# A change to a kernel

A Trainium2 kernel in Tile for eight cores. Each change is traced through the code before it is run; then its result is given, and at the end why.

## The inputs

From the reference program:

~~~python
kernel_name = 'mk_decoder_preln_d1_seqx_r4_4657a9'
~~~

The reference program's inputs, by name, type and shape, before any split over the cores:

~~~text
x: bfloat16 [8, 256, 512]
ctx_2048: bfloat16 [8, 256, 512]
L0_attn_in_proj_w: bfloat16 [10272, 512]
L0_attn_conv_w: bfloat16 [6144, 1, 4]
L0_attn_conv_b: bfloat16 [6144]
L0_attn_dt_bias: bfloat16 [32]
L0_attn_A_log: bfloat16 [32]
L0_attn_D: bfloat16 [32]
L0_attn_norm_w: bfloat16 [4096]
L0_attn_out_proj_w: bfloat16 [512, 4096]
L0_ffn_gate_up_proj: bfloat16 [4, 512, 1024]
L0_ffn_down_proj: bfloat16 [4, 512, 512]
~~~

## The kernel

This version passes the check below.

~~~python
import numpy as np
from contextlib import ExitStack
import concourse.bass as bass
import concourse.tile as tile
from concourse import mybir
ALL = ("core_a", "core_b", "hbm")
F32 = mybir.dt.float32
BF = mybir.dt.bfloat16
ACT = mybir.ActivationFunctionType
OP = mybir.AluOpType
AX = mybir.AxisListType
def input_shard_spec():
    return {"x": (ALL, None, None), "ctx_2048": (ALL, None, None)}
def _consts():
    ident = np.eye(128, dtype=np.float32)
    U = np.triu(np.ones((128, 128), np.float32))
    am = np.zeros((128, 128), np.float32)
    bm = np.zeros((128, 128), np.float32)
    for k in range(32):
        for i in range(4):
            am[96 + k, 4 * k + i] = 2.0 ** (30 * i)
            bm[96 + k, 4 * k + i] = -(2.0 ** (-14 - 30 * i))
        bm[96 + k, : 4 * k] = -(2.0**20)
    P = np.zeros((128, 128), np.float32)
    for tok in range(128):
        P[tok, (tok % 4) * 32 + tok // 4] = 1
    sel = np.zeros((128, 32), np.float32)
    for k in range(96):
        sel[k, k % 32] = 1
    bo = np.kron(np.eye(4), np.ones((32, 32))).astype(np.float32)
    mm = np.zeros((128, 4, 4), np.float32)
    for i in range(80):
        if i % 64 < 16:
            mm[i, (i % 64) // 4, i % 4] = 1
    return np.concatenate([ident, U, np.ones((128, 128), np.float32), bm, P, sel, bo, mm.reshape(128, 16), am], 1)
def kernel(tc, ins, outs):
    nc = tc.nc
    out = outs[0]
    x, ctx = ins["x"], ins["ctx_2048"]
    w_in, conv_w, conv_b = ins["L0_attn_in_proj_w"], ins["L0_attn_conv_w"], ins["L0_attn_conv_b"]
    w_out = ins["L0_attn_out_proj_w"]
    gup, dwn = ins["L0_ffn_gate_up_proj"], ins["L0_ffn_down_proj"]
    cnp = _consts()
    CW = cnp.shape[1]
    cd = nc.inline_tensor(cnp.astype(mybir.dt.np(BF)), name="kconst")
    V, S, G, T = nc.vector, nc.scalar, nc.gpsimd, nc.tensor
    with ExitStack() as st:
        cp = st.enter_context(tc.sbuf_pool(name="const", bufs=1))
        ps = st.enter_context(tc.psum_pool(name="ps", bufs=1))
        def bank(tag, bufs, shape, dt=F32, name=None):
            return ps.tile(shape, dt, name=name or tag, tag=tag, bufs=bufs)
        ET = mybir.EngineType
        st.enter_context(tc.manual_schedule(engines={ET.SP, ET.PE, ET.DVE, ET.Activation, ET.Pool}))
        def load_w(r0, R):
            w = wp.tile([128, 4, R], BF, name="w%d" % R, tag="w%d" % R, bufs=(1 if R == 32 else NW))
            nc.sync.dma_start_transpose(out=w[:], in_=w_in[r0 : r0 + R, :])
            return w
        NW = 8
        x_sb = cp.tile([128, 2, 512], BF, name="x_sb")
        S.dma_start(out=x_sb[:], in_=x[0].rearrange("(t p) e -> p t e", p=128))
        cst = cp.tile([128, CW], BF, name="cst")
        S.dma_start(out=cst[:], in_=cd[:, :])
        prm = cp.tile([48, 768], BF, name="prm")
        G.memset(prm[:, 640:768], 0.0)
        rows = cp.tile([128, 96], BF, name="rows")
        ctx_sb = cp.tile([128, 2, 512], BF, name="ctx_sb")
        wk = st.enter_context(tc.sbuf_pool(name="wk", bufs=1))
        wp = st.enter_context(tc.sbuf_pool(name="wst", bufs=1))
        wdt = load_w(10240, 32)
        nc.sync.dma_start(out=prm[:, 0:512], in_=conv_w.rearrange("(j p) o k -> j (p o k)", p=128))
        nc.sync.dma_start(out=prm[:, 512:640], in_=conv_b.rearrange("(j p) -> j p", p=128))
        nc.sync.dma_start(out=prm[0:32, 640:768], in_=ins["L0_attn_norm_w"].rearrange("(j p) -> j p", p=128))
        wbc = [load_w(8192, 512)]
        for i, n in enumerate(["L0_attn_dt_bias", "L0_attn_A_log", "L0_attn_D"]):
            nc.sync.dma_start(out=rows[:, 32 * i : 32 * i + 32], in_=ins[n][:].partition_broadcast(128))
        wbc += [load_w(8192 + 512 * i, 512) for i in range(1, 4)]
        wX, wZ, Wo = [], [], []
        for i in range(8):
            wX.append(load_w(4096 + 512 * i, 512))
            wZ.append(load_w(512 * i, 512))
            if i in (0, 2, 4, 7):
                j = min(i // 2, 3)
                wo = wp.tile([128, 8, 512], BF, name="wo", tag="wo", bufs=3)
                Wo.append(wo)
                nc.sync.dma_start_transpose(out=wo[:], in_=w_out[:, 1024 * j : 1024 * j + 1024])
            if i == 1:
                nc.sync.dma_start(out=ctx_sb[:], in_=ctx[0].rearrange("(t p) e -> p t e", p=128))
        gu, dn = [], []
        for hf in range(2):
            for e in range(4):
                w = wp.tile([128, 4, 512], BF, name="wgu", tag="w512", bufs=NW)
                nc.sync.dma_start(out=w[:], in_=gup[e].rearrange("(k p) f -> p k f", p=128)[:, :, 512 * hf : 512 * hf + 512])
                gu.append(w)
        for q in range(2):
            w = wp.tile([128, 8, 512], BF, name="wo", tag="wo", bufs=3)
            for e in range(2):
                nc.sync.dma_start(out=w[:, 4 * e : 4 * e + 4, :], in_=dwn[2 * q + e].rearrange("(k p) f -> p k f", p=128))
                dn.append(w[:, 4 * e : 4 * e + 4, :])
        ident = cst[:, 0:128]
        Ub = cst[:, 128:384]
        ones_bf = cst[:, 256:384]
        bmask = cst[:, 384:512]
        perm = cst[:, 512:640]
        sel = cst[:, 640:672]
        bones = cst[:, 672:800]
        mm = cst[:, 800:816].rearrange("p (j m) -> p j m", j=4)
        amask = cst[:, 816:944]
        S.preload_act_table_set("natural_log_exp_and_others")
        mhalf = cp.tile([128, 2], F32, name="mhalf")
        V.memset(mhalf[:], -0.5)
        xnT = cp.tile([128, 4, 256], BF, name="xnT")
        prT = cp.tile([128, 6, 48], F32, name="prT")
        ndt = cp.tile([128, 2, 32], F32, name="ndt")
        c96 = cp.tile([128, 384], BF, name="c96")
        selm = cp.tile([128, 32, 128], BF, name="selm")
        ctxT = cp.tile([128, 4, 8, 33], BF, name="ctxT")
        cA = [[cp.tile([128, 512], BF, name="cA%d%d" % (t, u)) for u in range(2)] for t in range(2)]
        qz = [cp.tile([128, 512], BF, name="qz%d" % hh) for hh in range(8)]
        mxr = cp.tile([128, 2, 128], BF, name="mxr")
        kmx = cp.tile([128, 2], F32, name="kmx")
        P = [cp.tile([128, 4, 512], BF, name="P%d" % i) for i in range(2)]
        rf = cp.tile([128, 96], F32, name="rf")
        x1 = [cp.tile([128, 512], F32, name="x1_%d" % t) for t in range(2)]
        x2 = [cp.tile([128, 512], F32, name="x2_%d" % t) for t in range(2)]
        qn = [cp.tile([128, 512], BF, name="qn%d" % t) for t in range(2)]
        flag = cp.tile([1, 2], mybir.dt.int32, name="flag")
        GE = (ET.PE, ET.DVE)
        SC = float(1.0 / np.sqrt(np.float32(32.0)))
        pa = st.enter_context(tc.sbuf_pool(name="pa", bufs=1))
        BC = pa.tile([128, 16, 256], BF, name="BC")
        CBm = pa.tile([128, 8, 384], BF, name="CBm")
        def stats(src, mv, sp):
            stt = sp.tile([128, 6], F32, name="lnst", tag="lnst", bufs=2)
            V.bn_stats(stt[:], src)
            V.bn_aggr(mv, stt[:])
        def rsq(var, n, mul, eps, sp):
            tmp = sp.tile([128, n], F32, name="rst%d" % n, tag="rst%d" % n, bufs=2)
            rs = sp.tile([128, n], F32, name="rsv%d" % n, tag="rsv%d" % n, bufs=2)
            V.tensor_scalar(tmp[:], var, mul, eps, OP.mult, OP.add)
            G.tensor_tensor(rs[:], tmp[:], mhalf[:, 0:n], OP.pow)
            return rs
        zps = []
        for i in range(4):
            zp = pa.tile([128, 2, 260], BF, name="zp%d" % i)
            G.memset(zp[:, :, 0:4], 0.0)
            zps.append(zp)
        xn = pa.tile([128, 2, 512], BF, name="xn")
        mv = pa.tile([128, 2, 2], F32, name="l1mv")
        for t in range(2):
            stats(x_sb[:, t, :], mv[:, t, :], pa)
        rs = rsq(mv[:, :, 1], 2, 1.0, 1e-5, pa)
        Uf = pa.tile([128, 256], F32, name="Uf")
        V.tensor_copy(Uf[:], Ub)
        for t in range(2):
            V.tensor_scalar(xn[:, t, :], x_sb[:, t, :], mv[:, t, 0:1], rs[:, t : t + 1], OP.subtract, OP.mult)
        tpp = bank("b", 3, [128, 6, 48], BF)
        for k in range(4):
            T.transpose(tpp[:, k, :], prm[:, 0:512].rearrange("j (p k) -> j p k", k=4)[:, :, k], ident[0:48, 0:48])
        T.transpose(tpp[:, 4, :], prm[:, 512:640], ident[0:48, 0:48])
        T.transpose(tpp[:, 5, :], prm[:, 640:768], ident[0:48, 0:48])
        for t in range(2):
            tp = bank("c", 2, [128, 4, 128], BF)
            for k in range(4):
                T.transpose(tp[:, k, :], xn[:, t, 128 * k : 128 * k + 128], ident)
            if t == 0:
                V.tensor_copy(xnT[:, :, 0:128], tp[:])
            else:
                V.tensor_copy(xnT[:, :, 128:256], tp[:])
        V.tensor_copy(prT[:], tpp[:])
        V.tensor_copy(rf[:], rows[:])
        f = lambda n, sh: pa.tile(sh, F32, name=n, bufs=1)
        eA = f("eA", [128, 32])
        S.activation(eA[:], rf[:, 32:64], ACT.Exp)
        def diag(blk, n):
            dg = pa.tile([128, n, 128], BF, name="dg", tag="dg%d" % n, bufs=4)
            G.affine_select(out=dg[:], in_=prT[:, 0:n, blk : blk + 1].to_broadcast([128, n, 128]),
                            compare_op=OP.is_equal, fill=0.0, base=0, pattern=[[0, n], [-1, 128]], channel_multiplier=1)
            return dg
        def mk_DI(g):
            d = pa.tile([128, 4, 128], BF, name="DIg", tag="DIg", bufs=L + 1)
            for i in range(4):
                h = 4 * g + i
                G.affine_select(out=d[:, i, :], in_=rf[:, 64 + h : 65 + h].to_broadcast([128, 128]),
                                compare_op=OP.is_equal, fill=0.0, base=0, pattern=[[-1, 128]], channel_multiplier=1)
            return d
        def mk_sel(q):
            G.tensor_copy(selm[0:96, 8 * q : 8 * q + 8], sel[0:96, 8 * q : 8 * q + 8, None].to_broadcast([96, 8, 128]))
            G.tensor_copy(selm[96:128, 8 * q : 8 * q + 8], amask[96:128, None, :].to_broadcast([32, 8, 128]))
        dps = bank("c", 2, [128, 2, 32])
        for t in range(2):
            for k in range(4):
                T.matmul(dps[:, t, :], xnT[:, k, 128 * t : 128 * t + 128], wdt[:, k, :], start=(k == 0), stop=(k == 3))
        v = f("v", [128, 2, 32])
        V.tensor_tensor(v[:], dps[:], rf[:, None, 0:32].to_broadcast([128, 2, 32]), OP.add)
        av_ = f("av", [128, 2, 32])
        V.scalar_tensor_tensor(av_[:], v[:], -1.0, v[:], OP.mult, OP.max)
        ev = f("ev", [128, 2, 32])
        S.activation(ev[:], av_[:], ACT.Exp, scale=-1.0)
        lg = f("lg1", [128, 2, 32])
        S.activation(lg[:], ev[:], ACT.Ln, bias=1.0)
        dt_f = f("dtf", [128, 2, 32])
        V.scalar_tensor_tensor(dt_f[:], v[:], 0.0, lg[:], OP.max, OP.add)
        dcl = f("dcl", [128, 2, 32])
        V.tensor_scalar(dcl[:], dt_f[:], 1e-37, None, OP.max)
        ldt = f("ldt", [128, 2, 32])
        S.activation(ldt[:], dcl[:], ACT.Ln)
        a3 = f("a3", [128, 2, 3, 32])
        for t in range(2):
            V.scalar_tensor_tensor(a3[:, t], dt_f[:, t : t + 1, :].to_broadcast([128, 3, 32]), -1.0,
                                   eA[:, None, :].to_broadcast([128, 3, 32]), OP.mult, OP.mult)
        def cums():
            cc = bank("c", 2, [128, 2, 32])
            T.matmul(cc[:, 0, :], Uf[:, 0:128], a3[:, 0, 0, :], start=True, stop=True)
            T.matmul(cc[:, 1, :], Uf[:, 0:128], a3[:, 1, 0, :], start=True, stop=False)
            T.matmul(cc[:, 1, :], Uf[:, 128:256], a3[:, 0, 0, :], start=False, stop=True)
            cr = bank("c", 2, [96, 256])
            a3m = a3[:].rearrange("p t r h -> p t (r h)")
            T.matmul(cr[:], a3m[:, 0, :], Uf[:], start=True, stop=False)
            T.matmul(cr[:, 128:256], a3m[:, 1, :], Uf[:, 0:128], start=False, stop=True)
            V.tensor_tensor(ndt[:], ldt[:], cc[:], OP.subtract)
            H = pa.tile([96, 256], BF, name="cH", bufs=1)
            V.tensor_copy(H[:], cr[:])
            R1 = pa.tile([96, 256], F32, name="cR1", bufs=1)
            V.tensor_tensor(R1[:], cr[:], H[:], OP.subtract)
            V.tensor_copy(c96[0:32, 0:256], H[0:32, :])
            M1 = pa.tile([96, 256], BF, name="cM1", bufs=1)
            V.tensor_copy(M1[:], R1[:])
            V.tensor_tensor(R1[:], R1[:], M1[:], OP.subtract)
            V.tensor_copy(c96[32:64, 0:256], M1[32:64, :])
            V.tensor_copy(c96[64:96, 0:256], R1[64:96, :])
            V.tensor_copy(c96[0:96, 256:384], c96[0:96, 128:256])
        L = 4
        zi = [0]
        def proj(w, pr):
            p = bank("a", 3, [128, 2, 256])
            for b in range(2):
                c0 = (2 * pr + b) * 128
                for k in range(4):
                    T.matmul(p[:, b, :], w[:, k, c0 : c0 + 128], xnT[:, k, :], start=(k == 0), stop=(k == 3))
            return p
        def zpad(p):
            zp = zps[zi[0] % 4]
            zi[0] += 1
            S.copy(zp[:, :, 4:260], p[:])
            return zp
        def dconv(zp, blk0):
            acc = pa.tile([128, 2, 256], BF, name="cacc", tag="cacc", bufs=2)
            for b in range(2):
                blk = blk0 + b
                V.tensor_scalar(acc[:, b, :], zp[:, b, 4:260], prT[:, 3, blk : blk + 1], prT[:, 4, blk : blk + 1], OP.mult, OP.add)
            for k in (2, 1, 0):
                for b in range(2):
                    blk = blk0 + b
                    V.scalar_tensor_tensor(acc[:, b, :], zp[:, b, k + 1 : k + 257], prT[:, k, blk : blk + 1], acc[:, b, :], OP.mult, OP.add)
            return acc
        def bc_pe(i, zp, dgs):
            cv = bank("b", 3, [128, 2, 256])
            for b in range(2):
                for k in range(4):
                    T.matmul(cv[:, b, :], dgs[b][:, k, :], zp[:, b, k + 1 : k + 257], start=(k == 0), stop=(k == 3))
            return cv
        def bc_pe_silu(i, cv):
            for b in range(2):
                blk = 2 * i + b
                S.activation(BC[:, blk, :], cv[:, b, :], ACT.Silu, bias=prT[:, 4, 32 + blk : 33 + blk])
        def x_pe(zp, dgs):
            cv = bank("b", 3, [128, 2, 2, 128], name="xcv")
            for b in range(2):
                for t in range(2):
                    for k in range(4):
                        T.matmul(cv[:, t, b, :], zp[:, b, 128 * t + k + 1 : 128 * t + k + 129], dgs[b][:, k, :], start=(k == 0), stop=False)
                    T.matmul(cv[:, t, b, :], ones_bf, dgs[b][:, 4, :], start=False, stop=True)
            return cv
        def x_tr(acc):
            cv = bank("b", 3, [128, 2, 2, 128], BF, name="xtr")
            for b in range(2):
                for t in range(2):
                    T.transpose(cv[:, t, b, :], acc[:, b, 128 * t : 128 * t + 128], ident)
            return cv
        Xs, zs, Ds, Es, ys, hs = {}, {}, {}, {}, {}, {}
        def bc_exp(g, t):
            h0 = 4 * g
            E = Es[g, t] = pa.tile([128, 4, 128 + 128 * t], BF, name="E%d" % t, tag="E%d" % t, bufs=2)
            if t == 0:
                bc = bank("a", 3, [128, 4, 128])
                for i in range(4):
                    T.matmul(bc[:, i, :], selm[:, h0 + i, :], c96[:, 0:128], start=True, stop=True)
                for i in range(4):
                    S.activation(E[:, i, :], bc[:, i, :], ACT.Exp, bias=ndt[:, 0, h0 + i : h0 + i + 1])
                return
            for j in range(2):
                bc = bank("a", 3, [128, 2, 256])
                for i in range(2):
                    T.matmul(bc[:, i, :], selm[:, h0 + 2 * j + i, :], c96[:, 128:384], start=True, stop=True)
                for i in range(2):
                    h = h0 + 2 * j + i
                    for s in range(2):
                        S.activation(E[:, 2 * j + i, 128 * s : 128 * s + 128], bc[:, i, 128 * s : 128 * s + 128], ACT.Exp, bias=ndt[:, s, h : h + 1])
        def emul(g, t):
            E, g0 = Es[g, t], 4 * (g % 2)
            if t == 0:
                V.tensor_tensor(E[:], E[:], CBm[:, g0 : g0 + 4, 0:128], OP.mult)
                V.tensor_tensor(E[:], E[:], Ds[g][:], OP.add)
                return
            for j in range(2):
                V.tensor_tensor(E[:, 2 * j : 2 * j + 2, :], E[:, 2 * j : 2 * j + 2, :], CBm[:, g0 + 2 * j : g0 + 2 * j + 2, 128:384], OP.mult)
            V.tensor_tensor(E[:, :, 128:256], E[:, :, 128:256], Ds[g][:], OP.add)
        def y_mm(g, t):
            E = Es.pop((g, t))
            y = ys[g, t] = bank("b", 3, [128, 4, 128], name="y")
            for i in range(4):
                for s in range(t + 1):
                    T.matmul(y[:, i, :], Xs[g][:, s, i, :], E[:, i, 128 * s : 128 * s + 128], start=(s == 0), stop=(s == t))
        def gate(g, t, eng=None):
            hT = pa.tile([128, 4, 128], BF, name="hT", tag="hT", bufs=4)
            V.tensor_tensor(hT[:], ys.pop((g, t))[:], zs[g][:, :, 128 * t : 128 * t + 128], OP.mult)
            h2 = pa.tile([128, 4, 128], BF, name="h2", tag="h2", bufs=2)
            (eng or G).tensor_tensor(h2[:], hT[:], hT[:], OP.mult)
            hs[g, t] = (hT, h2)
        def outp(g, t):
            op = bank("c", 2, [128, 512], name="op")
            for i in range(4):
                T.matmul(op[:], hs[g, t][0][:, i, :], Wo[g // 2][:, (4 * g + i) % 8, :], start=(i == 0), stop=(i == 3))
            return op
        def sumsq(l):
            ss = bank("b", 3, [128, len(l)], name="ss")
            for n, (g, t) in enumerate(l):
                h2 = hs.pop((g, t))[1]
                for i in range(4):
                    T.matmul(ss[:, n : n + 1], h2[:, i, :], ones_bf[:, 0:1], start=(i == 0), stop=(i == 3))
            return rsq(ss[:], len(l), 1.0 / 512, 1e-6, pa)
        def acc_x1(g, t, op, rs):
            V.scalar_tensor_tensor(x1[t][:], op[:], rs, x_sb[:, t, :] if g == 0 else x1[t][:], OP.mult, OP.add)
        def cb_mm(g):
            cb = bank("c", 2, [128, 384], name="cb")
            T.matmul(cb[:, 0:256], BC[:, g, 0:128], BC[:, 8 + g, :], start=True, stop=True)
            T.matmul(cb[:, 256:384], BC[:, g, 128:256], BC[:, 8 + g, 128:256], start=True, stop=True)
            V.tensor_copy(CBm[:, g, :], cb[:])
        def mk_dgs(i):
            dgs[i] = [diag(32 + 2 * i, 4), diag(33 + 2 * i, 4)]
        DV = (1, 3)
        dgs, zp, cv = {}, {}, {}
        mk_dgs(0)
        mk_dgs(2)
        zp[0] = zpad(proj(wbc[0], 0))
        zp[1] = zpad(proj(wbc[0], 1))
        a1 = dconv(zp[1], 34)
        cums()
        zp[2] = zpad(proj(wbc[1], 0))
        cv[0] = bc_pe(0, zp[0], dgs[0])
        bc_pe_silu(0, cv[0])
        mk_dgs(4)
        zp[3] = zpad(proj(wbc[1], 1))
        S.activation(BC[:, 2:4, :], a1[:], ACT.Silu)
        cv[2] = bc_pe(2, zp[2], dgs[2])
        bc_pe_silu(2, cv[2])
        mk_dgs(5)
        a3_ = dconv(zp[3], 38)
        zp[4] = zpad(proj(wbc[2], 0))
        zp[5] = zpad(proj(wbc[2], 1))
        mk_dgs(6)
        cv[4] = bc_pe(4, zp[4], dgs[4])
        bc_pe_silu(4, cv[4])
        zp[6] = zpad(proj(wbc[3], 0))
        S.activation(BC[:, 6:8, :], a3_[:], ACT.Silu)
        cv[5] = bc_pe(5, zp[5], dgs[5])
        bc_pe_silu(5, cv[5])
        mk_dgs(7)
        zp[7] = zpad(proj(wbc[3], 1))
        cb_mm(0)
        cb_mm(1)
        cv[6] = bc_pe(6, zp[6], dgs[6])
        bc_pe_silu(6, cv[6])
        xd = {0: [diag(0, 5), diag(1, 5)]}
        G.memset(c96[96:128, 128:256], 0.0)
        G.tensor_copy(c96[96:128, 0:128], bmask[96:128, :])
        G.tensor_copy(c96[96:128, 256:384], bmask[96:128, :])
        mk_sel(0)
        z0 = zpad(proj(wX[0], 0))
        cb_mm(2)
        cb_mm(3)
        cv[7] = bc_pe(7, zp[7], dgs[7])
        bc_pe_silu(7, cv[7])
        def attn_consts(t):
            G.tensor_copy(cA[t][0][0:64, :], ctx_sb[0:64, t, :])
            G.memset(cA[t][0][64:128, :], -1.0)
            G.tensor_copy(cA[t][1][64:128, :], ctx_sb[64:128, t, :])
            G.memset(cA[t][1][0:64, :], -1.0)
        k2s = {}
        def attn_ctx(t):
            tp = bank("c", 2, [128, 4, 128], BF)
            for k in range(4):
                T.transpose(tp[:, k, :], ctx_sb[:, t, 128 * k : 128 * k + 128], ident)
            V.tensor_copy(ctxT[:, :, 4 * t : 4 * t + 4, 0:32], tp[:].rearrange("p k (h c) -> p k h c", h=4))
            k2s[t] = pa.tile([128, 512], BF, name="k2", tag="k2", bufs=1)
            V.tensor_tensor(k2s[t][:], ctx_sb[:, t, :], ctx_sb[:, t, :], OP.mult)
        def attn_kb(t):
            kb = bank("c", 2, [128, 512], name="kb")
            T.matmul(kb[:], bones, k2s[t][:], start=True, stop=True)
            V.tensor_reduce(kmx[:, t : t + 1], kb[:], AX.X, OP.max)
        Ds[0] = mk_DI(0)
        for g in range(8):
            todo = [(g - lag, t) for t, lag in ((0, 1), (1, L)) if g - lag >= 0]
            Xs[g] = pa.tile([128, 2, 4, 128], BF, name="Xg", tag="Xg", bufs=L + 1)
            zs[g] = pa.tile([128, 4, 256], BF, name="zg", tag="zg", bufs=L + 1)
            if g > 0:
                z0 = zpad(proj(wX[g], 0))
            z1 = zpad(proj(wX[g], 1))
            acc = dconv(z1, 4 * g + 2)
            bc_exp(g, 0)
            if g + 1 - L >= 0:
                bc_exp(g + 1 - L, 1)
            if g == 0:
                cb_mm(4)
                cb_mm(5)
            for w in todo:
                y_mm(*w)
            cv0 = x_pe(z0, xd.pop(g))
            for w in todo:
                gate(*w)
            pz0 = proj(wZ[g], 0)
            S.activation(Xs[g][:, :, 0:2, :], cv0[:], ACT.Silu)
            S.activation(zs[g][:, 0:2, :], pz0[:], ACT.Silu)
            if g == 0:
                cb_mm(6)
                cb_mm(7)
            pz1 = proj(wZ[g], 1)
            S.activation(zs[g][:, 2:4, :], pz1[:], ACT.Silu)
            ops = []
            if todo:
                ops.append(outp(*todo[0]))
            cv1 = x_tr(acc)
            S.activation(Xs[g][:, :, 2:4, :], cv1[:], ACT.Silu)
            if len(todo) > 1:
                ops.append(outp(*todo[1]))
            emul(g, 0)
            if g + 1 - L >= 0:
                emul(g + 1 - L, 1)
            for j in range(4 * g, 4 * g + 4):
                V.tensor_scalar(Wo[j // 8][:, j % 8, :], Wo[j // 8][:, j % 8, :], prT[:, 5, j : j + 1], None, OP.mult)
            if todo:
                rs = sumsq(todo)
                for n, (gg, t) in enumerate(todo):
                    acc_x1(gg, t, ops[n], rs[:, n : n + 1])
            if g < 7:
                xd[g + 1] = [diag(4 * g + 4, 5), diag(4 * g + 5, 5)]
                Ds[g + 1] = mk_DI(g + 1)
            if g in (0, 2, 4):
                mk_sel(g // 2 + 1)
            if g == 1:
                G.memset(mxr[:], 0.0)
                V.memset(ctxT[:, :, :, 32:33], 1.0)
                for hh in range(8):
                    V.memset(qz[hh][:], 0.0)
            if g in (3, 5):
                attn_consts((g - 3) // 2)
                attn_ctx((g - 3) // 2)
            if g in (4, 6):
                attn_kb((g - 4) // 2)
        TMAX = float(32.0 * 75.0 * 75.0)
        oks, ons, fst = {}, {}, {}
        def ln_a(src, key):
            m = wk.tile([128, 2], F32, name="lnmv", tag="lnmv", bufs=2)
            stats(src, m[:], wk)
            fst[key] = (m, rsq(m[:, 1:2], 1, 1.0, 1e-5, wk))
        def ln_b(src, dst, key):
            m, r = fst.pop(key)
            V.tensor_scalar(dst, src, m[:, 0:1], r[:], OP.subtract, OP.mult)
        def q_apply(t):
            ln_b(x1[t][:], qn[t][:], ("q", t))
            q2 = wk.tile([128, 512], BF, name="q2", tag="q2", bufs=1)
            V.tensor_tensor(q2[:], qn[t][:], qn[t][:], OP.mult)
            for j in range(4):
                V.tensor_copy(qz[4 * t + j][32 * j : 32 * j + 32, :], qn[t][32 * j : 32 * j + 32, :])
            return q2
        def q_bound(t, q2):
            qb = bank("c", 2, [128, 512], name="qb")
            T.matmul(qb[:], bones, q2[:], start=True, stop=True)
            qmx = wk.tile([128, 1], F32, name="qmx", tag="qmx", bufs=2)
            V.tensor_reduce(qmx[:], qb[:], AX.X, OP.max)
            oks[t] = wk.tile([128, 1], BF, name="ok", tag="ok", bufs=2)
            V.tensor_scalar(oks[t][:], qmx[:], kmx[:, t : t + 1], TMAX, OP.mult, OP.is_le)
        def q_flag(t):
            fl = bank("c", 2, [1, 1], name="fl")
            T.matmul(fl[:], oks[t][:], ones_bf[:, 0:1], start=True, stop=True)
            V.tensor_copy(flag[:, t : t + 1], fl[:])
        def guard(t):
            v = nc.values_load(flag[0:1, t : t + 1], engines=GE, min_val=0, max_val=128)
            with tc.If(v < 128, preferred_fallthrough_block=False):
                row_max(t)
        def logits(t, j):
            Pj = P[j % 2]
            for n in range(4):
                lt = bank("a", 3, [128, 512], name="lt")
                T.matmul(lt[:], cA[t][j // 2][:, 128 * n : 128 * n + 128], qz[4 * t + j][:], start=True, stop=True)
                S.activation(Pj[:, n, :], lt[:], ACT.Exp, scale=SC)
        def av(t, j):
            hh, Pj = 4 * t + j, P[j % 2]
            if j == 0:
                ons[t] = wk.tile([128, 4, 4, 32], BF, name="on", tag="on", bufs=2)
            ov = bank("b", 3, [128, 4, 33], name="ov")
            for m in range(4):
                for n in range(4):
                    T.matmul(ov[:, m, :], Pj[:, n, 128 * m : 128 * m + 128], ctxT[:, n, hh, :], start=(n == 0), stop=(n == 3))
            rd = wk.tile([128, 4], F32, name="rd", tag="rd", bufs=2)
            V.reciprocal(rd[:], ov[:, :, 32])
            V.tensor_tensor(ons[t][:, :, j, :], ov[:, :, 0:32], rd[:, :, None].to_broadcast([128, 4, 32]), OP.mult)
        def fin(t):
            at = bank("b", 3, [128, 4, 128], name="at")
            for m in range(4):
                T.matmul(at[:, m, :], ons[t][:, m].rearrange("p j c -> p (j c)"), ident, start=True, stop=True)
            V.tensor_tensor(x2[t][:], at[:].rearrange("p a b -> p (a b)"), x1[t][:], OP.add)
        def row_max(t):
            for j in range(4):
                for m in range(4):
                    lg = bank("a", 3, [128, 512], name="lgf")
                    T.matmul(lg[:], qz[4 * t + j][:, 128 * m : 128 * m + 128], cA[t][j // 2][:], start=True, stop=True)
                    c = 4 * j + m
                    V.tensor_reduce(mxr[:, t, c : c + 1], lg[:], AX.X, OP.max)
            V.tensor_copy(mxr[:, t, 64:80], mxr[:, t, 0:16])
            mT = bank("b", 3, [80, 128], BF, name="mT")
            T.transpose(mT[:], mxr[:, t, 0:80], ident)
            for j in range(4):
                r0 = 64 if j // 2 == 0 else 0
                V.tensor_tensor(qz[4 * t + j][r0 : r0 + 16, :].rearrange("p (a b) -> p a b", a=4),
                                mT[r0 : r0 + 16, None, :].to_broadcast([16, 4, 128]),
                                mm[r0 : r0 + 16, j, :, None].to_broadcast([16, 4, 128]), OP.mult)
        F = {}
        def f_x2b(t):
            F["x2b", t] = wk.tile([128, 512], BF, name="x2b", tag="x2b", bufs=2)
            G.tensor_copy(F["x2b", t][:], x2[t][:])
        def f_tr(t):
            tp = bank("b", 3, [128, 4, 128], BF, name="tpx")
            for k in range(4):
                T.transpose(tp[:, k, :], F["xf", t][:, 128 * k : 128 * k + 128], perm)
            F["xfT", t] = wk.tile([128, 4, 128], BF, name="xfT", tag="xfT", bufs=2)
            V.tensor_copy(F["xfT", t][:], tp[:])
        def f_xf(t):
            F["xf", t] = wk.tile([128, 512], BF, name="xf", tag="xf", bufs=2)
            ln_b(x2[t][:], F["xf", t][:], ("f", t))
        def f_gu(t, hf):
            pg = F["pg", t, hf] = bank("c", 2, [128, 512], name="pg")
            for k in range(4):
                for e in range(4):
                    T.matmul(pg[32 * e : 32 * e + 32, :], F["xfT", t][:, k, 32 * e : 32 * e + 32],
                             gu[4 * hf + e][:, k, :], start=(k == 0), stop=(k == 3), tile_position=(0, 32 * e))
            if hf == 0:
                F["th", t] = wk.tile([128, 512], F32, name="th", tag="th", bufs=1)
                S.activation(F["th", t][:], pg[:], ACT.Tanh, scale=0.5)
        def f_act1(t):
            th = F["th", t]
            V.scalar_tensor_tensor(th[:], th[:], 1.0, F["pg", t, 0][:], OP.add, OP.mult)
        def f_act2(t):
            F["it", t] = wk.tile([128, 512], BF, name="it", tag="it", bufs=1)
            V.scalar_tensor_tensor(F["it", t][:], F["th", t][:], 0.5, F["pg", t, 1][:], OP.mult, OP.mult)
        def f_tr2(t):
            tp = bank("b", 3, [128, 4, 128], BF, name="tpi")
            for k in range(4):
                T.transpose(tp[:, k, :], F["it", t][:, 128 * k : 128 * k + 128], ident)
            F["iT", t] = wk.tile([128, 4, 128], BF, name="iT", tag="iT", bufs=1)
            V.tensor_copy(F["iT", t][:], tp[:])
        def f_dn(t):
            o = bank("b", 3, [128, 512], name="o")
            T.matmul(o[:], perm, F["x2b", t][:], start=True, stop=False, skip_group_check=True)
            for k in range(4):
                for e in range(4):
                    T.matmul(o[32 * e : 32 * e + 32, :], F["iT", t][:, k, 32 * e : 32 * e + 32], dn[e][:, k, :],
                             start=False, stop=(k == 3), skip_group_check=True, tile_position=(0, 32 * e))
            V.tensor_copy(mine[t][:], o[:])
        mine = [wk.tile([128, 512], BF, name="mine%d" % t) for t in range(2)]
        eb = {}
        eb1 = wk.tile([128, 8, 512], BF, name="eb1")
        def gather(t):
            eb[t] = wp.tile([128, 8, 512], BF, name="wo", tag="wo", bufs=3) if t == 0 else eb1
            with tc.collective(replica_groups=[list(range(8))], shared_outs=[eb[t][:]], sems=1) as c:
                (recv,) = c.sems
                c.remote_dma_broadcast_einops(eb[t][:], mine[t][:], remote_sem=recv, repeat="R p f -> S p R f")
                c.wait_inc(recv, 16, acquire=[eb[t][:]])
            for e in range(4):
                eng = nc.sync if e % 2 == 0 else nc.scalar
                eng.dma_start(out=out.rearrange("r (t g e) h -> t e g r h", t=2, e=4)[t, e],
                              in_=eb[t][32 * e : 32 * e + 32, :, :])
        def op1(g, t):
            op = outp(g, t)
            rs = sumsq([(g, t)])
            acc_x1(g, t, op, rs[:])
        y_mm(7, 0)
        y_mm(4, 1)
        gate(7, 0)
        bc_exp(5, 1)
        gate(4, 1)
        op1(7, 0)
        ln_a(x1[0][:], ("q", 0))
        emul(5, 1)
        op1(4, 1)
        bc_exp(6, 1)
        y_mm(5, 1)
        gate(5, 1)
        q2 = q_apply(0)
        emul(6, 1)
        op1(5, 1)
        q_bound(0, q2)
        bc_exp(7, 1)
        y_mm(6, 1)
        gate(6, 1)
        q_flag(0)
        emul(7, 1)
        op1(6, 1)
        guard(0)
        logits(0, 0)
        y_mm(7, 1)
        gate(7, 1)
        logits(0, 1)
        op1(7, 1)
        ln_a(x1[1][:], ("q", 1))
        av(0, 0)
        logits(0, 2)
        q2 = q_apply(1)
        av(0, 1)
        q_bound(1, q2)
        logits(0, 3)
        q_flag(1)
        av(0, 2)
        guard(1)
        logits(1, 0)
        av(0, 3)
        fin(0)
        ln_a(x2[0][:], ("f", 0))
        f_x2b(0)
        logits(1, 1)
        av(1, 0)
        f_xf(0)
        logits(1, 2)
        f_tr(0)
        av(1, 1)
        logits(1, 3)
        f_gu(0, 0)
        av(1, 2)
        f_gu(0, 1)
        av(1, 3)
        fin(1)
        ln_a(x2[1][:], ("f", 1))
        f_act1(0)
        f_x2b(1)
        f_xf(1)
        f_act2(0)
        f_tr(1)
        f_tr2(0)
        f_gu(1, 0)
        f_dn(0)
        f_gu(1, 1)
        f_act1(1)
        gather(0)
        f_act2(1)
        f_tr2(1)
        f_dn(1)
        gather(1)
~~~

## The check

Each version is built for the chip and then run in the instruction-level simulator with its race detector on. The run must end, and the outputs must be finite and agree with the reference within bounds. A version can fail by a data race, a semaphore race, a deadlock, NaN or inf, wrong values, a read of memory that it has not written, or a refusal by the build. The simulator fills memory that was never written with NaN and refuses most reads of bytes that still belong to an earlier tile. Tile gives a tile its slot at its first write; tiles of one tag take their slots in the order in which the code first writes them, while other ready work may be reordered; a deadlock over slots is found when the kernel is built.

## Change 1, to the kernel above

~~~diff
--- before.py
+++ after.py
@@ -108,6 +108,8 @@
         S.preload_act_table_set("natural_log_exp_and_others")
         mhalf = cp.tile([128, 2], F32, name="mhalf")
         V.memset(mhalf[:], -0.5)
+        wmt = cp.tile([128, 512], BF, name="wmt")
+        V.memset(wmt[:], 0.001)
         xnT = cp.tile([128, 4, 256], BF, name="xnT")
         prT = cp.tile([128, 6, 48], F32, name="prT")
         ndt = cp.tile([128, 2, 32], F32, name="ndt")
@@ -124,7 +126,7 @@
         x2 = [cp.tile([128, 512], F32, name="x2_%d" % t) for t in range(2)]
         qn = [cp.tile([128, 512], BF, name="qn%d" % t) for t in range(2)]
         flag = cp.tile([1, 2], mybir.dt.int32, name="flag")
-        GE = (ET.PE, ET.DVE)
+        GE = (ET.PE, ET.DVE, ET.Activation)
         SC = float(1.0 / np.sqrt(np.float32(32.0)))
         pa = st.enter_context(tc.sbuf_pool(name="pa", bufs=1))
         BC = pa.tile([128, 16, 256], BF, name="BC")
@@ -139,6 +141,10 @@
             V.tensor_scalar(tmp[:], var, mul, eps, OP.mult, OP.add)
             G.tensor_tensor(rs[:], tmp[:], mhalf[:, 0:n], OP.pow)
             return rs
+        def warm(n):
+            d = bank("a", 3, [128, 512], name="warm")
+            for _ in range(n):
+                T.matmul(d[:], wmt[:, 0:128], wmt[:], start=True, stop=True)
         zps = []
         for i in range(4):
             zp = pa.tile([128, 2, 260], BF, name="zp%d" % i)
@@ -149,6 +155,7 @@
         for t in range(2):
             stats(x_sb[:, t, :], mv[:, t, :], pa)
         rs = rsq(mv[:, :, 1], 2, 1.0, 1e-5, pa)
+        warm(6)
         Uf = pa.tile([128, 256], F32, name="Uf")
         V.tensor_copy(Uf[:], Ub)
         for t in range(2):
@@ -158,6 +165,7 @@
             T.transpose(tpp[:, k, :], prm[:, 0:512].rearrange("j (p k) -> j p k", k=4)[:, :, k], ident[0:48, 0:48])
         T.transpose(tpp[:, 4, :], prm[:, 512:640], ident[0:48, 0:48])
         T.transpose(tpp[:, 5, :], prm[:, 640:768], ident[0:48, 0:48])
+        warm(5)
         for t in range(2):
             tp = bank("c", 2, [128, 4, 128], BF)
             for k in range(4):
@@ -229,7 +237,7 @@
             V.tensor_copy(c96[32:64, 0:256], M1[32:64, :])
             V.tensor_copy(c96[64:96, 0:256], R1[64:96, :])
             V.tensor_copy(c96[0:96, 256:384], c96[0:96, 128:256])
-        L = 4
+        L = 3
         zi = [0]
         def proj(w, pr):
             p = bank("a", 3, [128, 2, 256])
@@ -280,7 +288,7 @@
         Xs, zs, Ds, Es, ys, hs = {}, {}, {}, {}, {}, {}
         def bc_exp(g, t):
             h0 = 4 * g
-            E = Es[g, t] = pa.tile([128, 4, 128 + 128 * t], BF, name="E%d" % t, tag="E%d" % t, bufs=2)
+            E = Es[g, t] = pa.tile([128, 4, 128 + 128 * t], BF, name="E%d" % t, tag="E%d" % t, bufs=2 + t)
             if t == 0:
                 bc = bank("a", 3, [128, 4, 128])
                 for i in range(4):
@@ -388,14 +396,14 @@
             G.memset(cA[t][1][0:64, :], -1.0)
         k2s = {}
         def attn_ctx(t):
-            tp = bank("c", 2, [128, 4, 128], BF)
+            tp = bank("b", 3, [128, 4, 128], BF)
             for k in range(4):
                 T.transpose(tp[:, k, :], ctx_sb[:, t, 128 * k : 128 * k + 128], ident)
             V.tensor_copy(ctxT[:, :, 4 * t : 4 * t + 4, 0:32], tp[:].rearrange("p k (h c) -> p k h c", h=4))
             k2s[t] = pa.tile([128, 512], BF, name="k2", tag="k2", bufs=1)
             V.tensor_tensor(k2s[t][:], ctx_sb[:, t, :], ctx_sb[:, t, :], OP.mult)
         def attn_kb(t):
-            kb = bank("c", 2, [128, 512], name="kb")
+            kb = bank("b", 3, [128, 512], name="kb")
             T.matmul(kb[:], bones, k2s[t][:], start=True, stop=True)
             V.tensor_reduce(kmx[:, t : t + 1], kb[:], AX.X, OP.max)
         Ds[0] = mk_DI(0)
@@ -406,13 +414,13 @@
             if g > 0:
                 z0 = zpad(proj(wX[g], 0))
             z1 = zpad(proj(wX[g], 1))
+            if g == 0:
+                cb_mm(4)
+                cb_mm(5)
             acc = dconv(z1, 4 * g + 2)
             bc_exp(g, 0)
             if g + 1 - L >= 0:
                 bc_exp(g + 1 - L, 1)
-            if g == 0:
-                cb_mm(4)
-                cb_mm(5)
             for w in todo:
                 y_mm(*w)
             cv0 = x_pe(z0, xd.pop(g))
@@ -421,9 +429,6 @@
             pz0 = proj(wZ[g], 0)
             S.activation(Xs[g][:, :, 0:2, :], cv0[:], ACT.Silu)
             S.activation(zs[g][:, 0:2, :], pz0[:], ACT.Silu)
-            if g == 0:
-                cb_mm(6)
-                cb_mm(7)
             pz1 = proj(wZ[g], 1)
             S.activation(zs[g][:, 2:4, :], pz1[:], ACT.Silu)
             ops = []
@@ -434,6 +439,9 @@
             if len(todo) > 1:
                 ops.append(outp(*todo[1]))
             emul(g, 0)
+            if g == 0:
+                cb_mm(6)
+                cb_mm(7)
             if g + 1 - L >= 0:
                 emul(g + 1 - L, 1)
             for j in range(4 * g, 4 * g + 4):
@@ -468,10 +476,10 @@
             V.tensor_scalar(dst, src, m[:, 0:1], r[:], OP.subtract, OP.mult)
         def q_apply(t):
             ln_b(x1[t][:], qn[t][:], ("q", t))
+            for j in range(4):
+                V.tensor_copy(qz[4 * t + j][32 * j : 32 * j + 32, :], qn[t][32 * j : 32 * j + 32, :])
             q2 = wk.tile([128, 512], BF, name="q2", tag="q2", bufs=1)
             V.tensor_tensor(q2[:], qn[t][:], qn[t][:], OP.mult)
-            for j in range(4):
-                V.tensor_copy(qz[4 * t + j][32 * j : 32 * j + 32, :], qn[t][32 * j : 32 * j + 32, :])
             return q2
         def q_bound(t, q2):
             qb = bank("c", 2, [128, 512], name="qb")
@@ -488,6 +496,10 @@
             v = nc.values_load(flag[0:1, t : t + 1], engines=GE, min_val=0, max_val=128)
             with tc.If(v < 128, preferred_fallthrough_block=False):
                 row_max(t)
+                for j in range(4):
+                    logits(t, j)
+                    if j < 3:
+                        av(t, j)
         def logits(t, j):
             Pj = P[j % 2]
             for n in range(4):
@@ -496,7 +508,7 @@
                 S.activation(Pj[:, n, :], lt[:], ACT.Exp, scale=SC)
         def av(t, j):
             hh, Pj = 4 * t + j, P[j % 2]
-            if j == 0:
+            if t not in ons:
                 ons[t] = wk.tile([128, 4, 4, 32], BF, name="on", tag="on", bufs=2)
             ov = bank("b", 3, [128, 4, 33], name="ov")
             for m in range(4):
@@ -585,44 +597,46 @@
             rs = sumsq([(g, t)])
             acc_x1(g, t, op, rs[:])
         y_mm(7, 0)
-        y_mm(4, 1)
-        gate(7, 0)
-        bc_exp(5, 1)
-        gate(4, 1)
-        op1(7, 0)
+        bc_exp(6, 1)
+        gate(7, 0, V)
+        y_mm(5, 1)
+        op70 = outp(7, 0)
+        rs70 = sumsq([(7, 0)])
+        emul(6, 1)
+        acc_x1(7, 0, op70, rs70[:])
         ln_a(x1[0][:], ("q", 0))
-        emul(5, 1)
-        op1(4, 1)
-        bc_exp(6, 1)
-        y_mm(5, 1)
-        gate(5, 1)
+        gate(5, 1, V)
+        bc_exp(7, 1)
+        op51 = outp(5, 1)
+        rs51 = sumsq([(5, 1)])
+        y_mm(6, 1)
         q2 = q_apply(0)
-        emul(6, 1)
-        op1(5, 1)
+        acc_x1(5, 1, op51, rs51[:])
+        logits(0, 0)
+        gate(6, 1, V)
+        emul(7, 1)
+        logits(0, 1)
+        op61 = outp(6, 1)
+        rs61 = sumsq([(6, 1)])
+        y_mm(7, 1)
         q_bound(0, q2)
-        bc_exp(7, 1)
-        y_mm(6, 1)
-        gate(6, 1)
+        acc_x1(6, 1, op61, rs61[:])
+        gate(7, 1, V)
         q_flag(0)
-        emul(7, 1)
-        op1(6, 1)
+        av(0, 0)
+        op71 = outp(7, 1)
+        rs71 = sumsq([(7, 1)])
+        logits(0, 2)
+        acc_x1(7, 1, op71, rs71[:])
+        ln_a(x1[1][:], ("q", 1))
+        av(0, 1)
+        q2 = q_apply(1)
+        logits(0, 3)
+        av(0, 2)
         guard(0)
-        logits(0, 0)
-        y_mm(7, 1)
-        gate(7, 1)
-        logits(0, 1)
-        op1(7, 1)
-        ln_a(x1[1][:], ("q", 1))
-        av(0, 0)
-        logits(0, 2)
-        q2 = q_apply(1)
-        av(0, 1)
         q_bound(1, q2)
-        logits(0, 3)
+        logits(1, 0)
         q_flag(1)
-        av(0, 2)
-        guard(1)
-        logits(1, 0)
         av(0, 3)
         fin(0)
         ln_a(x2[0][:], ("f", 0))
@@ -633,24 +647,25 @@
         logits(1, 2)
         f_tr(0)
         av(1, 1)
+        f_gu(0, 0)
+        f_gu(0, 1)
         logits(1, 3)
-        f_gu(0, 0)
+        f_act1(0)
+        f_act2(0)
         av(1, 2)
-        f_gu(0, 1)
+        guard(1)
+        f_tr2(0)
         av(1, 3)
         fin(1)
         ln_a(x2[1][:], ("f", 1))
-        f_act1(0)
+        f_dn(0)
         f_x2b(1)
         f_xf(1)
-        f_act2(0)
         f_tr(1)
-        f_tr2(0)
+        gather(0)
         f_gu(1, 0)
-        f_dn(0)
         f_gu(1, 1)
         f_act1(1)
-        gather(0)
         f_act2(1)
         f_tr2(1)
         f_dn(1)
~~~

### Trace

1. The diff in order.
 - `wmt` ([128,512] BF) is added and filled by DVE. `GE` gains Activation. `warm(n)` writes a tag-"a" bank and is called with 6 and 5.
 - `L` goes 4→3, which sets the lag of `todo` and `bufs=L + 1` for DIg, Xg and zg. Tag E1 gets 3 buffers.
 - `attn_ctx` and `attn_kb` move from tag "c" to "b". `cb_mm(4..7)` move within g=0.
 - `q_apply` copies into qz before q2. `guard` now also holds `logits` for all j and `av` for j<3. `av` tests `t not in ons`.
 - The tail is reordered: gates on V, `outp`/`sumsq`/`acc_x1` split apart, guards late, `gather(0)` before `f_gu(1,·)`.

2. `warm`. Its operands are `wmt[:, 0:128]` and `wmt[:]`, both BF in SBUF, and the output is 512 fp32, one 2 KiB bank. `V.memset(wmt[:], 0.001)` writes all of wmt before the first warm. The tile is never read, so its last access is the last matmul and the slot frees then. Each later owner of an "a" bank starts its columns with `start=True`, so the warm product is never added to. Closed.

3. Space. wmt adds 1024 B and the third E1 adds 4·256·2 = 2048 B. DIg gives back 1024, Xg 2·4·128·2 = 2048 and zg 4·256·2 = 2048. The net is −2048 B. PSUM stays at 3+3+2 = 8 banks.

4. Does L=3 still make every E before its read?
 - g=0 and g=1: `g + 1 - L` is negative, and the t=1 half of todo is empty.
 - g=2: `bc_exp(0,1)`, `emul(0,1)`. g=3: todo = (2,0),(0,1), and `y_mm(0,1)` pops a finished E.
 - g=7: todo = (6,0),(4,1), and (5,1) is built. The tail owes (7,0),(5,1),(6,1),(7,1), and exactly these appear. (4,1) is gone from the tail because the loop does it. Every (g,t) is accumulated once, and `g == 0` still comes first for both t.

5. Do the smaller rings hold?
 - Xs[0] is last read by `y_mm(0,1)` at g=3, and Xs[4] is first written at g=4. Xs[7] takes the slot of Xs[3], read last at g=6. Four suffice.
 - zs[0] is last read by `gate(0,1)` at g=3, the same spacing.
 - Ds[g] is last read by `emul(g,1)` at g+2, and Ds[g+4] is written at the end of g+3.
 - E1: in the tail (5,1) and (6,1) are live together, and (7,1) comes after `y_mm(5,1)`. Three are enough.
 - E0: `bc_exp(g,0)` precedes `y_mm(g-1,0)`, so two are live with two slots.

6. Weights. The fourth `wo` load needs the slot of Wo[0], last read by `outp(1,1)`, now at g=4. Wo[3] is first scaled at g=6, so its load can arrive. The dwn tiles take Wo[1] (last read at g=6) and Wo[2] (`outp(5,1)` in the tail). `eb[0]` is the seventh allocation and takes Wo[3]'s slot, last read by `outp(7,1)`, well before `gather(0)`.

7. CBm at g=0. `emul(0,0)` reads CBm 0..3, made before the loop. `emul(1,0)` reads 4..7; 4 and 5 come before `dconv`, and 6 and 7 after `emul(0,0)`, both inside g=0. BC 6, 7, 14 and 15 are written before the loop. No unwritten read.

8. Tag "c" in the tail, with two slots under in-order manual scheduling. The question is whether some allocation waits on a read issued later on an engine that it blocks.
 - op70 (s0), op51 (s1): `acc_x1(7,0)` precedes op51.
 - op61 (s0): free. qb0 (s1): `acc_x1(5,1)` came before it.
 - fl0 (s1): needs qb0 reduced, which the code places before `q_flag(0)`.
 - op71 (s0): op61 read by `acc_x1(6,1)`. qb1 (s1): flag copied. fl1 (s0): op71 read by `acc_x1(7,1)`.
 - pg(0,0) (s1), pg(0,1) (s0); `f_act1(0)` and `f_act2(0)` read both before `f_gu(1,0)`.
 Each release lies earlier in code order, so no cycle forms.

9. Tag "b", three slots: y70 s0, y51 s1, ss70 s2, ss51 s0 (after `gate(7,0,V)`), y61 s2 (after ss70 is read), ss61 s1 (after `gate(5,1,V)`), y71 s0, ov00 s2 (after `gate(6,1,V)`), ss71 s1, ov01 s0 (after `gate(7,1,V)`). None waits forward. kb and the `attn_ctx` tp are allocated after the iteration's sums and read at once.

10. Small tiles.
 - h2 has two slots: each `sumsq` precedes the second gate after it.
 - rsv1 in pa: rs70 is used before rs51 is made, rs51 before rs61, rs61 before rs71.
 - q2 has one buffer: `q_bound(0, q2)` stands before `q_apply(1)`, and the rebound name goes to `q_bound(1, q2)`.
 - th, it and iT have one buffer each: `f_act2(0)` precedes `f_gu(1,0)`, `f_tr2(0)` precedes `f_act2(1)`, and `f_dn(0)` precedes `f_tr2(1)`.

11. Does P keep the right head? logits(0,0)→P0, (0,1)→P1, av(0,0), (0,2)→P0, av(0,1), (0,3)→P1, av(0,2), guard(0), logits(1,0)→P0, av(0,3) reads P1. For t=1: av(1,2) reads P0, the guard follows, and av(1,3) reads P1 from logits(1,3). When the guard is taken, its loop ends with j=3 in P1 and av 0..2 rewritten, which agrees with the outer `av(t,3)`.

12. The conditional. Instructions inside run on PE, DVE and ACT, and `GE` now names all three. No Pool or SP instruction is inside. `ons[t]` already exists from `av(t,0)` outside, so no tile is created only on one path and read on the other. flag[t] is written by `q_flag(t)` before each `values_load`. `rd` inside is read at once.

13. Can Exp overflow before the guard decides? Layer-normed q gives about 32 to 100 per head block, ctx likewise if its scale is near one, so the product is far under TMAX = 180000 and the logits stay modest. If the bound fails, the first pass may overflow. The inputs' scale is not printed; the old version would also leave the branch idle for ordinary draws.

14. Table sets. Exp inside the If follows Exp outside at both guards. `f_gu(0,0)`'s Tanh comes before logits(1,3)'s Exp. The Trainium skill's ScalarE table page says the back end places loads per block.

15. `gather(0)` earlier. `mine[0]` is written in `f_dn(0)`, just before. The `nc.scalar` output DMA now stands on ACT ahead of the Tanh of `f_gu(1,0)`, so ACT waits for remote data. Each core's send needs `f_dn(0)` and stands behind the Pool work written before it, none of which depends on anything behind that wait, so likely no cross-core cycle exists. The weight transposes were consumed before, so none is in flight beside the remote writes (the skill's debugging page names that hang).

16. Weighing. No slot, order or value fault was found. The riskiest new access is the rewriting of P and `ons` on ACT and DVE inside the If; it is closed by `GE = (ET.PE, ET.DVE, ET.Activation)` and by `ons[t]` being made outside. What remains is the builder's handling of a larger conditional. The forecast is a pass.

Verdict before the run: it passes the check (chance of passing: 82 in 100).

### Result

The version passed the check.

## Why change 1 passed

A near version read memory that it had not written, or went out of bounds:

~~~text
concourse.bass_interp.WorkerFailure: Worker process crashed during simulation: 1 (exit code 1), 2 (exit code 1), 3 (exit code 1), 4 (exit code 1), 5 (exit code 1), 6 (exit code 1), 7 (exit code 1), 8 (exit code 1)
Worker 1 raised RuntimeError: Attempt to read data for sbuf tensor on_2211 (id: 256) accessed memory that's partially uninitialized
(The other workers' errors are in this exception's `raised`, and on stderr.)
~~~

From that version to this one:

~~~diff
--- before.py
+++ after.py
@@ -509,5 +509,5 @@
         def av(t, j):
             hh, Pj = 4 * t + j, P[j % 2]
-            if j == 0:
+            if t not in ons:
                 ons[t] = wk.tile([128, 4, 4, 32], BF, name="on", tag="on", bufs=2)
             ov = bank("b", 3, [128, 4, 33], name="ov")
~~~

The place that could most easily have broken is the new pass through `av` inside `guard`. The arm now calls `av(t, j)` for j = 0, 1, 2, after `av(t,0)`, `av(t,1)` and `av(t,2)` have already filled columns of `ons[t]` outside.

The near version keeps `if j == 0:`. While the kernel is traced, Python runs the arm's body whether or not the branch is taken on the chip, so `av(t,0)` inside rebinds `ons[t]` to a second tile. The outer `av(t,3)` then writes only `ons[t][:, :, 3, :]` of it, and `fin(t)` transposes all four j. With the arm not executed, j = 0 to 2 of that tile were never written. This fits "sbuf tensor on_2211 ... partially uninitialized". The name `on` is the one `av` gives; which t it was is not stated. That the arm was skipped is likely, as an executed arm would have written those columns.

`if t not in ons:` closes it. The tile is made once, by `av(t, 0)` ahead of each guard, and an executed arm overwrites the same bytes. The deciding rule comes from the code: a Python rebinding inside `tc.If` outlives the arm, while its writes happen only if the arm runs.

The trace in hindsight. Step 12 decided it: "`ons[t]` already exists from `av(t,0)` outside, so no tile is created only on one path and read on the other"; step 16 names the same place. Step 13 rests on input scales that are not printed and on a guess that the branch stays idle; the near version's message makes the idle branch likely. Step 15's claim that no transpose is in flight beside remote writes covers only this core's order; a faster peer's timing is not shown, and a simulator pass does not settle that for a chip. The pass settles the doubts on slots, space and the larger conditional's build. The values inside an executed arm remain not run, as far as the output shows.

To carry over. When a helper that creates a tile under a Python condition is also called inside a `tc.If` arm, check which tile its name holds after the arm and who wrote every part of that tile if the arm is skipped.
